# A change to a kernel

A Trainium2 kernel in raw Bass. Each change is traced through the code before it is run; then its result is given, and at the end why.

## The inputs

The reference program's inputs, by name, type and shape:

~~~text
L0_attn_hidden_states: float32 [32, 256, 128]
L0_attn_Wq: float32 [128, 128]
L0_attn_Wk: float32 [128, 128]
L0_attn_Wv: float32 [128, 128]
L0_attn_Wg: float32 [128, 128]
L0_attn_Wo: float32 [128, 128]
L0_attn_lepe_w: float32 [128, 1, 5]
L0_attn_lepe_b: float32 [128]
L0_ffn_W: float32 [128, 128]
L0_ffn_Wp: float32 [32, 128]
L0_ffn_bp: float32 [32]
L0_ffn_sim: float32 [32, 4]
L0_ffn_temp: float32 [1]
L0_ffn_Wd0: float32 [1, 128]
L0_ffn_Wu0: float32 [128, 1]
L0_ffn_Wd1: float32 [2, 128]
L0_ffn_Wu1: float32 [128, 2]
L0_ffn_Wd2: float32 [4, 128]
L0_ffn_Wu2: float32 [128, 4]
L0_ffn_Wd3: float32 [8, 128]
L0_ffn_Wu3: float32 [128, 8]
L1_attn_W: float32 [128, 384]
L1_attn_b: float32 [384]
L1_ffn_w_gate: float32 [16, 128]
L1_ffn_w1_e: float32 [16, 64, 128]
L1_ffn_w3_e: float32 [16, 64, 128]
L1_ffn_w2_e: float32 [16, 128, 64]
L1_ffn_w1_s: float32 [128, 128]
L1_ffn_w3_s: float32 [128, 128]
L1_ffn_w2_s: float32 [128, 128]
~~~

## The kernel

This version passes the check below. Parts that the changes do not touch are left out, as marked.

~~~python
from contextlib import ExitStack
import numpy as np
import concourse.bass as bass
from concourse import mybir
ALU = mybir.AluOpType
ACT = mybir.ActivationFunctionType
AX = mybir.AxisListType
F32 = mybir.dt.float32
F32R = mybir.dt.float32r
BF16 = mybir.dt.bfloat16
P = 128
SEQ = 256
TILES = 4
BLOCK = TILES * P
# ... lines 15 to 20 left out
EXPERTS, GROUPS, EF = 16, 4, 64
CHUNKS = EXPERTS * EF // P
UNITS = P // EXPERTS
KV = P + HEADS
LOGITS = PROJ + len(RANKS)
ALLCH = CHUNKS + 1
# ... lines 27 to 31 left out
WEIGHT_COLS = {}
CONST_COLS = {}
def _place(table, parts):
    at = 0
# ... lines 36 to 39 left out
N_WEIGHT = _place(WEIGHT_COLS, [("w1", ALLCH * P), ("w3", ALLCH * P), ("qk", 2 * P), ("g", P), ("v", P), ("base", P),
                                ("proj", PROJ), ("logit", len(RANKS)), ("down", RANK_PAD), ("cq", P), ("ck", P),
                                ("cv", P), ("gate", EXPERTS)])
W_LATE, W_SPLIT = WEIGHT_COLS["w3"][1], WEIGHT_COLS["v"][1]
W_SMALL = WEIGHT_COLS["down"][1] - WEIGHT_COLS["proj"][0]
N_CONST = _place(CONST_COLS, [("w2", ALLCH * P), ("sel_exp", CHUNKS * P), ("ident", P), ("wo", P), ("cos", BLOCK),
# ... lines 46 to 51 left out
C_LATE = CONST_COLS["sel_exp"][1]
# ... lines 53 to 57 left out
        self.sem, self.per = sem, per
    def at(self, n, k=None):
        return n * self.per + (self.per if k is None else k)
def started(n):
    return not (isinstance(n, int) and n == 0)
def build(nc, x_dram, weight_dram, whole_dram, out_dram):
# ... lines 64 to 72 left out
    with ExitStack() as ctx:
        def sb(name, shape, dt=F32):
            return ctx.enter_context(nc.sbuf_tensor(name, shape, dt))
        def sig(name, per=1):
            return Signal(ctx.enter_context(nc.semaphore(name)), per)
        bank = [ctx.enter_context(nc.psum_tensor(f"bank{i}", [P, BLOCK], F32)) for i in range(8)]
# ... lines 79 to 88 stand in the diff
        def lo(name, a=0, b=None):
            lo_, up_ = WEIGHT_COLS[name]
# ... lines 91 to 105 stand in the diff
        clamp_t = sb("clamp_t", [P, 1])
        escale = sb("escale", [P, 1])
# ... lines 108 to 114 left out
        xT = [sb(f"x{k}T", [P, BLOCK]) for k in range(4)]
# ... lines 116 to 122 left out
        qk = sb("qk", [P, TILES, 2 * P])
# ... lines 124 to 159 left out
        first = sb("first", [P, TILES, 4])
# ... lines 161 to 193 left out
        place = sb("place", [P, TILES, EXPERTS])
        tied = sb("tied", [P, TILES, EXPERTS])
        chosen = sb("chosen", [P, TILES, EXPERTS])
        wsel = sb("wsel", [P, TILES, EXPERTS])
        wsum = sb("wsum", [P, TILES])
        wsum_e = sb("wsum_e", [P, TILES])
        winv = sb("winv", [P, TILES])
        comb = sb("comb", [P, TILES, P])
# ... lines 202 to 208 stand in the diff
        p_xT = [sig(f"p_x{k}T") for k in range(4)]
        a_xT = [sig(f"a_x{k}T") for k in range(4)]
        a_x0h, g_x0l, a_x3h, g_x3l = sig("a_x0h"), sig("g_x0l"), sig("a_x3h"), sig("g_x3l")
        p_qk, p_v, p_g, p_kv = sig("p_qk", 2), sig("p_v"), sig("p_g"), sig("p_kv")
        p_qT, p_vT, p_num = sig("p_qT"), sig("p_vT"), sig("p_num", SEQS)
        p_aT, p_y = sig("p_aT"), sig("p_y")
        v_rope, g_qk, a_v, a_g = sig("v_rope", 6), sig("g_qk", 2), sig("a_v"), sig("a_g")
        v_kv, a_qT, a_vT, a_tap, v_conv = sig("v_kv"), sig("a_qT"), sig("a_vT", SEQS), sig("a_tap"), sig("v_conv", TAPS - 1)
# ... lines 217 to 224 left out
        p_small, p_dnT, p_up = sig("p_small"), sig("p_dnT"), sig("p_up")
        B_NORM2, B_LOGITS = 4, 7
        v_b, g_b, a_b, v_down, a_dnT = sig("v_b", 13), sig("g_b"), sig("a_b"), sig("v_down", len(RANKS) + 2), sig("a_dnT")
        g_x2b, a_small = sig("g_x2b"), sig("a_small")
        p_cq, p_ck, p_cv, p_s, p_pT, p_av = sig("p_cq"), sig("p_ck"), sig("p_cv"), sig("p_s", 2), sig("p_pT", 2), sig("p_av")
        a_cq, a_ck, a_cv, v_max, a_exp, a_pT, v_rinv = (sig("a_cq"), sig("a_ck"), sig("a_cv"), sig("v_max", 4),
                                                        sig("a_exp", 4), sig("a_pT", 2), sig("v_rinv"))
        R_MASKED, R_TOP = 13, 17
# ... lines 233 to 251 stand in the diff
                sp.wait_ge(v_res[0].sem, v_res[0].at(n))
                nc.sync.dma_start(x_in[:, half], x_view[n + 2]).then_inc(x_ld[half].sem, 16)
# ... lines 254 to 267 left out
        def _(pe):
            mm = nc.tensor.matmul
            def mm3(out, wh, wl, mh, ml):
                mm(out, wh, mh, start=True, stop=False)
                mm(out, wh, ml, start=False, stop=False)
                return mm(out, wl, mh, start=False, stop=True)
            def tile(ap, t):
                return ap[:, t * P:(t + 1) * P]
            def transpose_tiles(out, src, eye, parts=P):
# ... lines 277 to 285 stand in the diff
            pe.wait_ge(setup_v.sem, 7)
            mm(A1[:, 0:4], const("wp", PROJ), sim_s[:], start=True, stop=True)
            mm(B0[:, 0:4], const("bprep", PROJ), sim_s[:], start=True, stop=True).then_inc(setup_p.sem, 1)
            pe.wait_ge(setup_v.sem, 12)
            pe.wait_ge(setup_a.sem, 4)
            def a_xT_(n, half, load):
                pe.wait_ge(x_ld[half].sem, x_ld[half].at(load))
                if started(n):
                    pe.wait_ge(v_mix.sem, v_mix.at(n - 1))
                transpose_tiles(A0, lambda t: x_in[:, half, t], ident).then_inc(p_xT[0].sem, 1)
            def a_vT_(n):
                pe.wait_ge(g_x0l.sem, g_x0l.at(n))
                if started(n):
                    pe.wait_ge(v_res[0].sem, v_res[0].at(n - 1))
                mm3(A1[:], hi("v"), lo("v"), x0T_hi[:], x0T_lo[:]).then_inc(p_vT.sem, 1)
            def a_qk(n):
                for h, b in ((0, A0), (1, A1)):
                    if h == 1:
                        pe.wait_ge(a_vT.sem, a_vT.at(n))
                    for i in range(2):
# ... lines 306 to 309 left out
                        last = mm(out, xl, hi("qk"), start=False, stop=True)
                    last.then_inc(p_qk.sem, 1)
# ... lines 312 to 314 left out
            def a_kv(n):
                pe.wait_ge(g_qk.sem, g_qk.at(n))
                pe.wait_ge(a_v.sem, a_v.at(n))
                for s in range(SEQS):
                    for i in range(2):
                        last = mm(A1[:, s * SEQ:s * SEQ + KV], qk[:, 2 * s + i, P:2 * P], v_one[:, 2 * s + i, :],
                           start=i == 0, stop=i == 1)
                last.then_inc(p_kv.sem, 1)
            def a_v_(n):
                pe.wait_ge(a_cent.sem, a_cent.at(n))
                pe.wait_ge(v_rope.sem, v_rope.at(n))
                transpose_tiles(A1, lambda t: tile(v_cent, t), ident).then_inc(p_v.sem, 1)
            def a_qT_(n):
                pe.wait_ge(a_g.sem, a_g.at(n))
                transpose_tiles(A0, lambda t: qk[:, t, 0:P], ident).then_inc(p_qT.sem, 1)
            def a_num_(n):
                pe.wait_ge(a_qT.sem, a_qT.at(n))
                pe.wait_ge(v_kv.sem, v_kv.at(n))
                for s, b in ((0, A0), (1, A1)):
                    for i in range(2):
                        last = mm(b[:, i * SEQ:i * SEQ + KV], tile(qT, 2 * s + i), kv_m[:, s, :], start=True, stop=True)
                    last.then_inc(p_num.sem, 1)
# ... lines 337 to 339 left out
            def a_out(n):
                pe.wait_ge(g_oT.sem, g_oT.at(n))
                for t in range(TILES):
                    last = mm(tile(A1, t), tile(oT, t), const("wo"), start=True, stop=True)
                last.then_inc(p_y.sem, 1)
            def b_xT(n):
                pe.wait_ge(v_x1.sem, v_x1.at(n))
                if started(n):
                    pe.wait_ge(a_pT.sem, a_pT.at(n - 1, 1))
# ... lines 349 to 358 stand in the diff
                transpose_tiles(B0, lambda t: down_x[:, t].rearrange("p a r -> p (a r)"), ident, parts=3 * SUB).then_inc(p_dnT.sem, 1)
            def b_up(n):
                pe.wait_ge(a_dnT.sem, a_dnT.at(n))
                if started(n):
                    pe.wait_ge(a_ez.sem, a_ez.at(n - 1))
                for t in range(TILES):
                    mm(tile(B1, t), tile(xT[1], t), raw("base"), start=True, stop=False)
                    last = mm(tile(B1, t), tile(downT, t), up_x[:], start=False, stop=True)
                last.then_inc(p_up.sem, 1)
            def c_xT(n):
                pe.wait_ge(a_x2.sem, a_x2.at(n))
                transpose_tiles(B0, lambda t: x2[:, t], ident).then_inc(p_xT[2].sem, 1)
            def c_project(n):
                pe.wait_ge(a_xT[2].sem, a_xT[2].at(n))
                mm(B1[:], raw("cq"), xT[2][:], start=True, stop=True).then_inc(p_cq.sem, 1)
                mm(B0[:], raw("ck"), xT[2][:], start=True, stop=True).then_inc(p_ck.sem, 1)
            def c_value(n):
                pe.wait_ge(a_cq.sem, a_cq.at(n))
                for t in range(TILES):
                    last = mm(tile(B1, t), tile(xT[2], t), raw("cv"), start=True, stop=True)
                last.then_inc(p_cv.sem, 1)
            def c_scores(n):
                pe.wait_ge(a_ck.sem, a_ck.at(n))
                for s, b in ((0, B0), (1, B1)):
# ... lines 383 to 390 left out
                    mm(b[:, 2 * P:3 * P], q1, k1, start=False, stop=True).then_inc(p_s.sem, 1)
            def c_pT(n):
                for s, b in ((0, B0), (1, B1)):
                    pe.wait_ge(a_exp.sem, a_exp.at(n, 2 * s + 2))
                    for i in range(3):
                        last = nc.tensor.transpose(b[:, i * P:(i + 1) * P], prob[:, s, i * P:(i + 1) * P], ident)
                    last.then_inc(p_pT.sem, 1)
            def c_av(n):
                pe.wait_ge(a_pT.sem, a_pT.at(n))
                for s in range(SEQS):
                    mm(tile(B1, 2 * s), probT[:, s, 0:P], cv[:, 2 * s], start=True, stop=True)
                    mm(tile(B1, 2 * s + 1), probT[:, s, P:2 * P], cv[:, 2 * s], start=True, stop=False)
                    last = mm(tile(B1, 2 * s + 1), probT[:, s, 2 * P:3 * P], cv[:, 2 * s + 1], start=False, stop=True)
                last.then_inc(p_av.sem, 1)
            def r_xT(n, odd):
                pe.wait_ge(g_x3.sem, g_x3.at(n))
                transpose_tiles(B1, lambda t: x3[odd][:, t], ident).then_inc(p_xT[3].sem, 1)
            def r_gate(n):
                pe.wait_ge(a_x3h.sem, a_x3h.at(n))
                for t in range(TILES):
                    last = mm(B1[:, t * EXPERTS:(t + 1) * EXPERTS], tile(xT[3], t), raw("gate"), start=True, stop=True)
                last.then_inc(p_gate.sem, 1)
            def d_cT(n):
                pe.wait_ge(v_r.sem, v_r.at(n))
                if started(n):
                    pe.wait_ge(v_hid.sem, v_hid.at(n - 1))
                transpose_tiles(CB, lambda t: comb[:, t], ident).then_inc(p_cT.sem, 1)
            def d_hidden(n, odd, c):
                xh, xl = x3T_hi[odd], x3T_lo[odd]
                if c == 0:
                    pe.wait_ge(g_x3l.sem, g_x3l.at(n))
                if c > 0 or started(n):
                    pe.wait_ge(a_silu.sem, a_silu.at(n, c))
                w = c * P, (c + 1) * P
                mm3(GB[:], hi("w1", *w), lo("w1", *w), xh[:], xl[:]).then_inc(p_G.sem, 1)
                if c > 0 or started(n):
# ... lines 427 to 440 stand in the diff
            def turn(i, odd, load=None):
                a, b, c, d, e = live(i), live(i - 1), live(i - 2), live(i - 3), live(i - 4)
                if d: d_hidden(i - 3, 1 - odd, 0)
                if a: a_xT_(i, odd, load)
                if c: c_scores(i - 2)
                if d: d_cT(i - 3)
                if a: a_vT_(i)
                if e: d_yT(i - 4)
                if d: d_hidden(i - 3, 1 - odd, 1)
                if c: c_pT(i - 2)
                if a: a_qk(i)
                if c: c_av(i - 2)
                if b: b_xT(i - 1)
                if a: a_g_(i)
                if d: d_down(i - 3, 0)
                if b: b_small(i - 1)
                if d: d_hidden(i - 3, 1 - odd, 2)
                if a: a_v_(i)
                if d: d_down(i - 3, 1)
                if d: d_hidden(i - 3, 1 - odd, 3)
                if d: d_down(i - 3, 2)
                if a: a_kv(i)
                if a: a_qT_(i)
                if d: d_hidden(i - 3, 1 - odd, 4)
                if c: r_xT(i - 2, odd)
                if d: d_down(i - 3, 3)
                if a: a_num_(i)
                if d: d_hidden(i - 3, 1 - odd, 5)
                if c: r_gate(i - 2)
                if b: b_dnT(i - 1)
                if d: d_down(i - 3, 4)
                if b: b_up(i - 1)
                if d: d_hidden(i - 3, 1 - odd, 6)
                if a: a_aT(i)
                if d: d_down(i - 3, 5)
                if d: d_hidden(i - 3, 1 - odd, 7)
                if d: d_down(i - 3, 6)
                if d: d_hidden(i - 3, 1 - odd, 8)
                if d: d_down(i - 3, 7)
                if b: c_xT(i - 1)
                if a: a_out(i)
                if b: c_project(i - 1)
                if d: d_down(i - 3, 8)
                if b: c_value(i - 1)
# ... lines 485 to 491 stand in the diff
                turn(2 * k + LEAD + 1, 1, k + LEAD // 2)
# ... lines 493 to 495 left out
        def _(act):
            fn = nc.scalar.activation
            act.wait_ge(k_in.sem, 16)
            act.wait_ge(setup_v.sem, 2)
            fn(escale[:], clamp_t[:], ACT.Exp).then_inc(setup_a.sem, 1)
# ... lines 501 to 507 stand in the diff
                act.wait_ge(late_in.sem, LATE_LOADS * 16)
# ... lines 509 to 514 stand in the diff
            def b_layer_norm(n):
                act.wait_ge(g_ln[1].sem, g_ln[1].at(n))
                for t in range(TILES):
                    fn(x2[:, t, :], res[1][:, t, :], ACT.Identity, scale=rstd[1][:, t:t + 1],
                       bias=shift[:, t:t + 1]).then_inc(a_x2.sem, 1)
            def x0_hi(n):
                act.wait_ge(p_xT[0].sem, p_xT[0].at(n))
                fn(x0T_hi[:], A0[:], ACT.Copy).then_inc(a_x0h.sem, 1)
                fn(xT[0][:], A0[:], ACT.Copy).then_inc(a_xT[0].sem, 1)
            def a_v_(n):
                act.wait_ge(p_v.sem, p_v.at(n))
                fn(v_one[:, :, 0:P], A1[:].rearrange("p (t d) -> p t d", t=TILES), ACT.Copy).then_inc(a_v.sem, 1)
            def a_g_(n):
                act.wait_ge(p_g.sem, p_g.at(n))
                fn(gT[:], A0[:], ACT.Copy).then_inc(a_g.sem, 1)
            def a_qT_(n):
                act.wait_ge(p_qT.sem, p_qT.at(n))
                fn(qT[:], A0[:], ACT.Copy).then_inc(a_qT.sem, 1)
            def a_vT_(n):
                act.wait_ge(p_vT.sem, p_vT.at(n))
                for s in range(SEQS):
                    fn(vT[:, s, 2:2 + SEQ], A1[:, s * SEQ:(s + 1) * SEQ], ACT.Identity,
                       accum_out=v_sum[:, s:s + 1]).then_inc(a_vT.sem, 1)
                act.wait_ge(a_vT.sem, a_vT.at(n))
                fn(neg_mean[:], v_sum[:], ACT.Copy, scale=-1.0 / SEQ).then_inc(a_mean.sem, 1)
                act.wait_ge(a_mean.sem, a_mean.at(n))
                for s in range(SEQS):
                    fn(v_cent[:, s * SEQ:(s + 1) * SEQ], vT[:, s, 2:2 + SEQ], ACT.Identity,
                       bias=neg_mean[:, s:s + 1]).then_inc(a_cent.sem, 1)
# ... lines 544 to 546 left out
            def b_exp(n):
                act.wait_ge(v_b.sem, v_b.at(n, B_LOGITS))
                fn(lg_e[:], lg_s[:], ACT.Exp).then_inc(a_b.sem, 1)
            def b_small(n):
                act.wait_ge(p_small.sem, p_small.at(n))
                fn(small[:].rearrange("p t c -> p (t c)"), B0[:, 0:TILES * W_SMALL], ACT.Copy).then_inc(a_small.sem, 1)
            def b_dnT(n):
                act.wait_ge(p_dnT.sem, p_dnT.at(n))
                fn(downT[:], B0[0:3 * SUB, :], ACT.Copy).then_inc(a_dnT.sem, 1)
            def c_qkv(n):
                act.wait_ge(p_cq.sem, p_cq.at(n))
                fn(cqT[:], B1[:], ACT.Identity, scale=C_SCALE, bias=bcq_s[:]).then_inc(a_cq.sem, 1)
                act.wait_ge(p_ck.sem, p_ck.at(n))
                fn(ckT[:], B0[:], ACT.Identity, bias=const("bck")).then_inc(a_ck.sem, 1)
                act.wait_ge(p_cv.sem, p_cv.at(n))
                fn(cv[:].rearrange("p t d -> p (t d)"), B1[:], ACT.Copy).then_inc(a_cv.sem, 1)
# ... lines 563 to 569 left out
            def c_pT(n):
                for s, b in ((0, B0), (1, B1)):
                    act.wait_ge(p_pT.sem, p_pT.at(n, s + 1))
                    fn(probT[:, s, :], b[:, 0:3 * P], ACT.Copy).then_inc(a_pT.sem, 1)
            def r_hi(n, odd):
                act.wait_ge(p_xT[3].sem, p_xT[3].at(n))
                fn(xT[3][:], B1[:], ACT.Copy).then_inc(a_xT[3].sem, 1)
                fn(x3T_hi[odd][:], B1[:], ACT.Copy).then_inc(a_x3h.sem, 1)
            def r_exp(n):
                act.wait_ge(p_gate.sem, p_gate.at(n))
                fn(ez[:], B1[:, 0:TILES * EXPERTS], ACT.Exp, scale=-1.0).then_inc(a_ez.sem, 1)
            def d_silu(n, c):
                act.wait_ge(p_G.sem, p_G.at(n, c + 1))
# ... lines 583 to 588 stand in the diff
            def turn(i, odd):
                a, b, c, d, e = live(i), live(i - 1), live(i - 2), live(i - 3), live(i - 4)
                if d: d_silu(i - 3, 0)
                if a: x0_hi(i)
                if c: c_exp(i - 2)
# ... lines 594 to 619 stand in the diff
                    split_late()
                turn(i, i % 2)
# ... lines 622 to 627 left out
        def _(dve):
            tt, ts, stt, red = (nc.vector.tensor_tensor, nc.vector.tensor_scalar, nc.vector.scalar_tensor_tensor,
                                nc.vector.tensor_reduce)
            dve.wait_ge(k_in.sem, 16)
            sim = const("sim", PROJ)
            tt(sim_sq[:], sim, sim, ALU.mult).then_inc(setup_v.sem, 1)
            ts(clamp_t[:], const("temp"), CLAMP_MAX, None, ALU.min).then_inc(setup_v.sem, 1)
            nc.vector.tensor_copy(ident_b[:], ident).then_inc(setup_v.sem, 1)
            nc.vector.tensor_copy(causal_b[:], const("causal")).then_inc(setup_v.sem, 1)
            dve.wait_ge(setup_p.sem, 1)
            ts(sim_n2[:], A0[0:PROJ, 0:4], 1e-24, None, ALU.max).then_inc(setup_v.sem, 1)
            nc.vector.memset(down_x[:], 0.0).then_inc(setup_v.sem, 1)
            dve.wait_ge(setup_g.sem, 2)
            dve.wait_ge(setup_a.sem, 1)
# ... lines 642 to 651 stand in the diff
            dve.wait_ge(setup_g.sem, 2 + 3)
            dve.wait_ge(setup_v.sem, 12)
            def split_late():
                dve.wait_ge(late_in.sem, LATE_LOADS * 16)
                dve.wait_ge(setup_a.sem, 4 + 4)
# ... lines 657 to 662 stand in the diff
                return ap.rearrange("p (t d) -> p t d", t=TILES)
            def per_tile(ap, w=4):
# ... lines 665 to 667 left out
            def a_rope(n):
                half = HD // 2
                for h, b in ((0, A0), (1, A1)):
# ... lines 671 to 673 left out
                    tt(out[:, :, 0:half], src[:, :, half:HD], sin[:, :, 0:half], ALU.mult).then_inc(v_rope.sem, 1)
                    tt(out[:, :, half:HD], src[:, :, 0:half], sin[:, :, half:HD], ALU.mult).then_inc(v_rope.sem, 1)
# ... lines 676 to 682 stand in the diff
                return b[:].rearrange("p (t c) -> p t c", t=2)
            def a_den(n):
                for s, b in ((0, A0), (1, A1)):
# ... lines 686 to 695 left out
            def a_mix(n):
# ... lines 697 to 699 left out
                for s in range(SEQS):
                    stt(mixT[:, s * SEQ:(s + 1) * SEQ], A0[:, s * SEQ:(s + 1) * SEQ], neg_mean[:, s:s + 1], conv[:, s],
                        ALU.subtract, ALU.add).then_inc(v_mix.sem, 1)
# ... lines 703 to 706 left out
            def a_layer_norm(n):
                dve.wait_ge(g_ln[0].sem, g_ln[0].at(n))
                for t in range(TILES):
                    ts(x1[:, t, :], res[0][:, t, :], mean[0][:, t:t + 1], rstd[0][:, t:t + 1],
                       ALU.subtract, ALU.mult).then_inc(v_x1.sem, 1)
            def a_res(n, half):
                dve.wait_ge(p_y.sem, p_y.at(n))
                tt(res[0][:], x_in[:, half], tiles(A1[:]), ALU.add).then_inc(v_res[0].sem, 1)
                norm_stats(0, n)
            def b_norm(n, part):
                bb = lambda k: dve.wait_ge(v_b.sem, v_b.at(n, k))
                if part == 0:
                    dve.wait_ge(a_small.sem, a_small.at(n))
                    tt(proj_b[:], small[:, :, 0:LOGITS], all_tiles(b_logit[:], LOGITS), ALU.add).then_inc(v_b.sem, 1)
                if part == 1:
                    bb(1)
                    tt(proj_sq[:], proj_b[:, :, 0:PROJ], proj_b[:, :, 0:PROJ], ALU.mult).then_inc(v_b.sem, 1)
                    bb(2)
                    red(proj_n2[:], proj_sq[:], AX.X, ALU.add).then_inc(v_b.sem, 1)
                    bb(3)
                    ts(proj_n2c[:], proj_n2[:], 1e-24, None, ALU.max).then_inc(v_b.sem, 1)
            def b_logits(n):
# ... lines 729 to 734 left out
                tt(lg_s[:], lg[:], per_tile(lg_max[:]), ALU.subtract).then_inc(v_b.sem, 1)
            def b_first(n):
                bb = lambda k: dve.wait_ge(v_b.sem, v_b.at(n, k))
                bb(7)
                stt(cand[:], lg_s[:], 0.0, all_tiles(const("order")), ALU.is_equal, ALU.mult).then_inc(v_b.sem, 1)
                bb(8)
                red(cand_max[:], cand[:], AX.X, ALU.max).then_inc(v_b.sem, 1)
                bb(9)
                tt(first[:], cand[:], per_tile(cand_max[:]), ALU.is_equal).then_inc(v_b.sem, 1)
            def b_weigh(n):
# ... lines 745 to 750 left out
                tt(ret[:], first[:], per_tile(lw_max[:]), ALU.mult).then_inc(v_b.sem, 1)
# ... lines 752 to 762 left out
            def conv_tap(n, j):
                taps = const("taps")
                if j == 1:
                    dve.wait_ge(a_tap.sem, a_tap.at(n))
                else:
                    dve.wait_ge(v_conv.sem, v_conv.at(n, j - 1))
                stt(conv[:], vT[:, :, j:j + SEQ], taps[:, j:j + 1], conv[:], ALU.mult, ALU.add).then_inc(v_conv.sem, 1)
            def r_groups(r, part):
# ... lines 771 to 793 left out
                if part == 4:
# ... lines 795 to 797 left out
                    tt(g_diff[:], gscore[:].unsqueeze(2).broadcast_to(spread), gscore[:].unsqueeze(3).broadcast_to(spread),
                       ALU.subtract).then_inc(v_r.sem, 1)
                    rr(8)
                    stt(groups(g_tie[:]), groups(g_diff[:]), 0.0, all_tiles(const("before"), GROUPS * GROUPS),
                        ALU.is_equal, ALU.mult).then_inc(v_r.sem, 1)
# ... lines 803 to 812 left out
            def b_res(n):
                dve.wait_ge(p_up.sem, p_up.at(n))
                tt(res[1][:], x1[:], tiles(B1[:]), ALU.add).then_inc(v_res[1].sem, 1)
                norm_stats(1, n)
# ... lines 817 to 831 left out
            def r_combine(n):
# ... lines 833 to 848 left out
                tt(place[:], count[:], per_tile(n_above[:], EXPERTS), ALU.add).then_inc(v_r.sem, 1)
# ... lines 850 to 862 left out
                each = [P, TILES, EXPERTS, UNITS]
                tt(comb[:].rearrange("p t (e r) -> p t e r", r=UNITS), wsel[:].unsqueeze(3).broadcast_to(each),
                   winv[:].unsqueeze(2).unsqueeze(3).broadcast_to(each), ALU.mult).then_inc(v_r.sem, 1)
            def d_gu(n, c):
                dve.wait_ge(a_silu.sem, a_silu.at(n, c + 1))
                dve.wait_ge(p_U.sem, p_U.at(n, c + 1))
# ... lines 869 to 881 stand in the diff
                    dve.wait_ge(g_cent.sem, g_cent.at(n - 1))
                dve.wait_ge(p_yT.sem, p_yT.at(n))
                tt(res[3][:], x3[odd][:], tiles(YB[:]), ALU.add).then_inc(v_res[3].sem, 1)
                norm_stats(3, n)
            def turn(i, odd):
                a, b, c, d, e = live(i), live(i - 1), live(i - 2), live(i - 3), live(i - 4)
                if c: c_max(i - 2)
                if d: d_gu(i - 3, 0)
                if d: d_hid(i - 3, 0)
                if e: d_res(i - 4, odd)
                if b: a_layer_norm(i - 1)
                if a: a_rope(i)
                if c: c_res(i - 2)
                if d: d_gu(i - 3, 1)
                if d: d_hid(i - 3, 1)
                if b: b_norm(i - 1, 0)
                if d: d_gu(i - 3, 2)
                if b: b_norm(i - 1, 1)
                if d: d_hid(i - 3, 2)
                if d: d_gu(i - 3, 3)
                if a: a_kv(i)
                if b: b_logits(i - 1)
                if d: d_hid(i - 3, 3)
                if a: conv_tap(i, 1)
                if d: d_gu(i - 3, 4)
                if b: b_first(i - 1)
                if b: b_weigh(i - 1)
                if d: d_hid(i - 3, 4)
                if a: conv_tap(i, 2)
                if a: conv_tap(i, 3)
                if d: d_gu(i - 3, 5)
                if a: conv_tap(i, 4)
                if a: a_den(i)
                if a: a_att(i)
                if c: r_groups(i - 2, 0)
                if d: d_hid(i - 3, 5)
                if c: r_groups(i - 2, 1)
                if b: b_res(i - 1)
                if d: d_gu(i - 3, 6)
                if a: a_mix(i)
                if c: r_groups(i - 2, 2)
                if d: d_hid(i - 3, 6)
                if c: r_groups(i - 2, 3)
                if d: d_gu(i - 3, 7)
                if d: d_hid(i - 3, 7)
                if c: r_groups(i - 2, 4)
                if d: d_gu(i - 3, 8)
                if a: a_res(i, odd)
                if c: r_combine(i - 2)
            for i in range(LEAD):
                if i == 1:
# ... lines 933 to 940 left out
        def _(pool):
            tt = nc.gpsimd.tensor_tensor
            pool.wait_ge(k_in.sem, 16)
            nc.gpsimd.memset(v_one[:, :, P:KV], 1.0).then_inc(setup_g.sem, 1)
            pool.wait_ge(setup_v.sem, 5)
# ... lines 946 to 958 left out
            def ln_of(k, n):
# ... lines 960 to 978 left out
            def b_norm(n):
                pool.wait_ge(v_b.sem, v_b.at(n, B_NORM2))
                tt(proj_rn[:], proj_n2c[:], const("neg_half"), ALU.pow).then_inc(g_b.sem, 1)
# ... lines 982 to 984 left out
            def x0_lo(n):
                pool.wait_ge(a_x0h.sem, a_x0h.at(n))
                pool.wait_ge(a_xT[0].sem, a_xT[0].at(n))
                tt(x0T_lo[:], xT[0][:], x0T_hi[:].bitcast(F32), ALU.subtract).then_inc(g_x0l.sem, 1)
            def x3_lo(n, odd):
                pool.wait_ge(a_xT[3].sem, a_xT[3].at(n))
                pool.wait_ge(a_x3h.sem, a_x3h.at(n))
                tt(x3T_lo[odd][:], xT[3][:], x3T_hi[odd][:].bitcast(F32), ALU.subtract).then_inc(g_x3l.sem, 1)
            def c_norm(n, odd):
                pool.wait_ge(g_ln[2].sem, g_ln[2].at(n))
# ... lines 995 to 1000 stand in the diff
                pool.wait_ge(g_cent.sem, g_cent.at(n))
                if started(n):
                    pool.wait_ge(x_st.sem, x_st.at(n - 1))
# ... lines 1004 to 1021 stand in the diff
                turn(2 * k + LEAD, 0)
                turn(2 * k + LEAD + 1, 1)
# ... lines 1024 to 1041 left out
    c["before"] = np.tile((g[None, :] < g[:, None]).reshape(1, -1), (P, 1))
# ... lines 1043 to 1057 left out
def kernel(**inputs):
# ... lines 1059 to 1065 left out
    down = np.concatenate([moe("w2_e").transpose(0, 2, 1).reshape(EXPERTS * EF, P), moe("w2_s").T], axis=0)
# ... lines 1067 to 1076 left out
    whole = _constants()
# ... lines 1078 to 1096 left out
~~~

## The check

Each version is built for the chip and then run in the instruction-level simulator with its race detector on. The run must end, and the outputs must be finite and agree with the reference within bounds. A version can fail by a data race, a semaphore race, a deadlock, NaN or inf, wrong values, a read of memory that it has not written, or a refusal by the build. The simulator fills memory that was never written with NaN and refuses most reads of bytes that still belong to an earlier tile.

## Change 1, to the kernel above

~~~diff
--- before.py
+++ after.py
@@ -79,10 +79,17 @@
         GB, UB, CB, YB = bank[0:4]
         A0, A1 = bank[4:6]
         B0, B1 = bank[6:8]
-        w_raw = sb("w_raw", [P, N_WEIGHT])
+        with ExitStack() as early:
+            w_stage = early.enter_context(nc.sbuf_tensor("w_stage", [P, W_LATE], F32))
+            w2_stage = early.enter_context(nc.sbuf_tensor("w2_stage", [P, ALLCH * P], F32))
+        w2_hi = sb("w2_hi", [P, ALLCH * P], F32R)
+        w2_lo = sb("w2_lo", [P, ALLCH * P], F32R)
+        hid_hi = sb("hid_hi", [P, 2, BLOCK], F32R)
+        yT = sb("yT", [P, BLOCK])
+        w_raw = sb("w_raw", [P, N_WEIGHT - W_LATE])
         w_hi = sb("w_hi", [P, W_SPLIT], F32R)
         w_lo = sb("w_lo", [P, W_SPLIT], F32R)
-        whole = sb("whole", [P, N_CONST])
+        whole = sb("whole", [P, N_CONST - C_LATE])
         def hi(name, a=0, b=None):
             lo_, up_ = WEIGHT_COLS[name]
             return w_hi[:, lo_ + a:(up_ if b is None else lo_ + b)]
@@ -91,15 +98,17 @@
             return w_lo[:, lo_ + a:(up_ if b is None else lo_ + b)]
         def by_unit(name):
             a, b = WEIGHT_COLS[name]
-            return w_raw[:, a:a + CHUNKS * P].rearrange("p (e c r) -> p c e r", e=EXPERTS, r=UNITS)
+            return w_stage[:, a:a + CHUNKS * P].rearrange("p (e c r) -> p c e r", e=EXPERTS, r=UNITS)
         def routed(ap):
             return ap[:, 0:CHUNKS * P].rearrange("p (c e r) -> p c e r", e=EXPERTS, r=UNITS)
         def shared(name):
             a, b = WEIGHT_COLS[name]
-            return w_raw[:, a + CHUNKS * P:b]
+            return w_stage[:, a + CHUNKS * P:b]
         def const(name, parts=P):
             a, b = CONST_COLS[name]
-            return whole[0:parts, a:b]
+            return whole[0:parts, a - C_LATE:b - C_LATE]
+        def raw(name, last=None):
+            return w_raw[:, WEIGHT_COLS[name][0] - W_LATE:WEIGHT_COLS[last or name][1] - W_LATE]
         ident = const("ident")
         ident_b = sb("ident_b", [P, P], BF16)
         causal_b = sb("causal_b", [P, P], BF16)
@@ -202,7 +211,7 @@
         silu = sb("silu", [P, 2, BLOCK])
         gu = sb("gu", [P, 2, BLOCK])
         hid = sb("hid", [P, 2, BLOCK])
-        yT = sb("yT", [P, BLOCK])
+        hid_lo = sb("hid_lo", [P, 2, BLOCK], F32R)
         w_in, k_in, late_in, x_st = sig("w_in"), sig("k_in"), sig("late_in"), sig("x_st", 16)
         x_ld = [sig(f"x_ld{i}", 16) for i in range(2)]
         setup_v, setup_a, setup_p, setup_g = sig("setup_v"), sig("setup_a"), sig("setup_p"), sig("setup_g")
@@ -233,19 +242,20 @@
         p_gate, a_ez, v_r, p_cT = sig("p_gate"), sig("a_ez"), sig("v_r", 29), sig("p_cT")
         p_G, p_U, p_w2, p_yT = sig("p_G", ALLCH), sig("p_U", ALLCH), sig("p_w2", ALLCH), sig("p_yT")
         a_silu, v_gu, v_hid, a_y = sig("a_silu", ALLCH), sig("v_gu", ALLCH), sig("v_hid", CHUNKS), sig("a_y")
+        a_hidh, g_hidl = sig("a_hidh", ALLCH), sig("g_hidl", ALLCH)
         block = ctx.enter_context(nc.Block())
         @block.sync
         def _(sp):
-            nc.sync.dma_start(whole[:, C_LATE:], whole_dram[:, C_LATE:]).then_inc(k_in.sem, 16)
+            nc.sync.dma_start(whole[:], whole_dram[:, C_LATE:]).then_inc(k_in.sem, 16)
             nc.sync.dma_start(x_in[:, 0], x_view[0]).then_inc(x_ld[0].sem, 16)
-            nc.sync.dma_start(w_raw[:, W_LATE:], weight_dram[:, W_LATE:]).then_inc(w_in.sem, 16)
+            nc.sync.dma_start(w_raw[:], weight_dram[:, W_LATE:]).then_inc(w_in.sem, 16)
             nc.sync.dma_start(x_in[:, 1], x_view[1]).then_inc(x_ld[1].sem, 16)
-            nc.sync.dma_start(w_raw[:, 0:W_LATE], weight_dram[:, 0:W_LATE]).then_inc(late_in.sem, 16)
+            nc.sync.dma_start(w_stage[:], weight_dram[:, 0:W_LATE]).then_inc(late_in.sem, 16)
             a, b = CONST_COLS["w2"]
-            nc.sync.dma_start(whole[:, a + CHUNKS * P:b], whole_dram[:, a + CHUNKS * P:b]).then_inc(late_in.sem, 16)
+            nc.sync.dma_start(w2_stage[:, CHUNKS * P:], whole_dram[:, a + CHUNKS * P:b]).then_inc(late_in.sem, 16)
             for e in range(EXPERTS):
                 rows, cols = e * EF % P, a + e * EF // P * P
-                nc.sync.dma_start(whole[e * UNITS:(e + 1) * UNITS, a:a + CHUNKS * P].rearrange("p (c d) -> p c d", d=P),
+                nc.sync.dma_start(w2_stage[e * UNITS:(e + 1) * UNITS, 0:CHUNKS * P].rearrange("p (c d) -> p c d", d=P),
                                   whole_dram[rows:rows + EF, cols:cols + P].rearrange("(c r) d -> r c d", r=UNITS)
                                   ).then_inc(late_in.sem, 16)
             def load_after(n, half):
@@ -277,9 +287,6 @@
                 for t in range(TILES):
                     last = nc.tensor.transpose(out[0:parts, t * P:(t + 1) * P], src(t), eye)
                 return last
-            def raw(name, a=0, b=None):
-                first, end = WEIGHT_COLS[name]
-                return w_raw[:, first + a:(end if b is None else first + b)]
             pe.wait_ge(k_in.sem, 16)
             pe.wait_ge(setup_v.sem, 1)
             mm(A0[0:PROJ, 0:4], const("ones", PROJ)[:, 0:PROJ], sim_sq[:], start=True, stop=True).then_inc(setup_p.sem, 1)
@@ -349,10 +356,9 @@
                 transpose_tiles(B0, lambda t: x1[:, t], ident).then_inc(p_xT[1].sem, 1)
             def b_small(n):
                 pe.wait_ge(a_xT[1].sem, a_xT[1].at(n))
-                a, b = WEIGHT_COLS["proj"][0], WEIGHT_COLS["down"][1]
-                w = b - a
+                w = W_SMALL
                 for t in range(TILES):
-                    last = mm(B0[:, t * w:(t + 1) * w], tile(xT[1], t), w_raw[:, a:b], start=True, stop=True)
+                    last = mm(B0[:, t * w:(t + 1) * w], tile(xT[1], t), raw("proj", "down"), start=True, stop=True)
                 last.then_inc(p_small.sem, 1)
             def b_dnT(n):
                 pe.wait_ge(v_down.sem, v_down.at(n))
@@ -427,14 +433,13 @@
                     pe.wait_ge(v_gu.sem, v_gu.at(n, c))
                 mm3(UB[:], hi("w3", *w), lo("w3", *w), xh[:], xl[:]).then_inc(p_U.sem, 1)
             def d_down(n, c):
-                if c < CHUNKS:
-                    pe.wait_ge(v_hid.sem, v_hid.at(n, c + 1))
-                else:
-                    pe.wait_ge(v_gu.sem, v_gu.at(n))
+                pe.wait_ge(g_hidl.sem, g_hidl.at(n, c + 1))
                 if c == 0 and started(n):
                     pe.wait_ge(v_res[3].sem, v_res[3].at(n - 1))
-                a = CONST_COLS["w2"][0] + c * P
-                mm(YB[:], whole[:, a:a + P], hid[:, c % 2], start=c == 0, stop=c == CHUNKS).then_inc(p_w2.sem, 1)
+                wh, wl = tile(w2_hi, c), tile(w2_lo, c)
+                mm(YB[:], wh, hid_hi[:, c % 2], start=c == 0, stop=False)
+                mm(YB[:], wh, hid_lo[:, c % 2], start=False, stop=False)
+                mm(YB[:], wl, hid_hi[:, c % 2], start=False, stop=c == CHUNKS).then_inc(p_w2.sem, 1)
             def d_yT(n):
                 pe.wait_ge(a_y.sem, a_y.at(n))
                 transpose_tiles(YB, lambda t: tile(yT, t), ident).then_inc(p_yT.sem, 1)
@@ -485,7 +490,7 @@
             for i in range(LEAD):
                 if i == 3:
                     pe.wait_ge(late_in.sem, LATE_LOADS * 16)
-                    pe.wait_ge(setup_v.sem, 12 + 4)
+                    pe.wait_ge(setup_v.sem, 12 + 5)
                 turn(i, i % 2, i // 2)
             with pe.Fori(0, loops) as k:
                 turn(2 * k + LEAD, 0, k + LEAD // 2)
@@ -501,7 +506,7 @@
             fn(bcq_s[:], const("bcq"), ACT.Copy, scale=C_SCALE).then_inc(setup_a.sem, 1)
             fn(up_x[:], const("up", 3 * SUB), ACT.Copy).then_inc(setup_a.sem, 1)
             act.wait_ge(w_in.sem, 16)
-            fn(w_hi[:, W_LATE:], w_raw[:, W_LATE:W_SPLIT], ACT.Copy).then_inc(setup_a.sem, 1)
+            fn(w_hi[:, W_LATE:], raw("qk", "v"), ACT.Copy).then_inc(setup_a.sem, 1)
             act.wait_ge(setup_a.sem, 4)
             act.wait_ge(setup_v.sem, 12)
             def split_late():
@@ -509,6 +514,8 @@
                 for name in ("w1", "w3"):
                     fn(routed(hi(name)), by_unit(name), ACT.Copy).then_inc(setup_a.sem, 1)
                     fn(hi(name, CHUNKS * P), shared(name), ACT.Copy).then_inc(setup_a.sem, 1)
+                act.wait_ge(setup_v.sem, 12 + 4)
+                fn(w2_hi[:], w2_stage[:], ACT.Copy).then_inc(setup_a.sem, 1)
             def copy_xT(n, k, b):
                 act.wait_ge(p_xT[k].sem, p_xT[k].at(n))
                 fn(xT[k][:], b[:], ACT.Copy).then_inc(a_xT[k].sem, 1)
@@ -583,6 +590,16 @@
                 if c > 1 or started(n):
                     act.wait_ge(v_gu.sem, v_gu.at(n, max(c - 1, 0)))
                 fn(silu[:, c % 2], GB[:], ACT.Silu).then_inc(a_silu.sem, 1)
+            def d_hi(n, c):
+                if c < CHUNKS:
+                    act.wait_ge(v_hid.sem, v_hid.at(n, c + 1))
+                else:
+                    act.wait_ge(v_gu.sem, v_gu.at(n))
+                if c == 0 and isinstance(n, int) and n == 0:
+                    act.wait_ge(setup_v.sem, 12 + 5)
+                if c > 1 or started(n):
+                    act.wait_ge(p_w2.sem, p_w2.at(n, max(c - 1, 0)))
+                fn(hid_hi[:, c % 2], hid[:, c % 2], ACT.Copy).then_inc(a_hidh.sem, 1)
             def d_y(n):
                 act.wait_ge(p_w2.sem, p_w2.at(n))
                 fn(yT[:], YB[:], ACT.Copy).then_inc(a_y.sem, 1)
@@ -594,26 +611,35 @@
                 if a: a_vT_(i)
                 if c: c_pT(i - 2)
                 if d: d_silu(i - 3, 1)
+                if d: d_hi(i - 3, 0)
                 if b: copy_xT(i - 1, 1, B0)
                 if a: a_g_(i)
                 if b: b_small(i - 1)
                 if d: d_silu(i - 3, 2)
+                if d: d_hi(i - 3, 1)
                 if a: a_v_(i)
                 if a: a_tap0(i)
                 if d: d_silu(i - 3, 3)
+                if d: d_hi(i - 3, 2)
                 if a: a_qT_(i)
                 if d: d_silu(i - 3, 4)
+                if d: d_hi(i - 3, 3)
                 if b: b_exp(i - 1)
                 if c: r_hi(i - 2, odd)
                 if d: d_silu(i - 3, 5)
+                if d: d_hi(i - 3, 4)
                 if c: r_exp(i - 2)
                 if b: b_dnT(i - 1)
                 if d: d_silu(i - 3, 6)
+                if d: d_hi(i - 3, 5)
                 if d: d_silu(i - 3, 7)
+                if d: d_hi(i - 3, 6)
                 if b: b_layer_norm(i - 1)
                 if d: d_silu(i - 3, 8)
+                if d: d_hi(i - 3, 7)
                 if b: copy_xT(i - 1, 2, B0)
                 if b: c_qkv(i - 1)
+                if d: d_hi(i - 3, 8)
                 if d: d_y(i - 3)
             for i in range(LEAD):
                 if i == 1:
@@ -642,10 +668,9 @@
             stt(sim_s[:], sim, escale[0:PROJ, 0:1], sim_rn[:], ALU.mult, ALU.mult).then_inc(setup_v.sem, 1)
             dve.wait_ge(w_in.sem, 16)
             dve.wait_ge(setup_a.sem, 4)
-            tt(w_lo[:, W_LATE:], w_raw[:, W_LATE:W_SPLIT], w_hi[:, W_LATE:].bitcast(F32), ALU.subtract).then_inc(setup_v.sem, 1)
+            tt(w_lo[:, W_LATE:], raw("qk", "v"), w_hi[:, W_LATE:].bitcast(F32), ALU.subtract).then_inc(setup_v.sem, 1)
             dve.wait_ge(setup_p.sem, 2)
-            a, b = WEIGHT_COLS["logit"]
-            nc.vector.tensor_copy(w_raw[:, a:b], A1[:, 0:4]).then_inc(setup_v.sem, 1)
+            nc.vector.tensor_copy(raw("logit"), A1[:, 0:4]).then_inc(setup_v.sem, 1)
             nc.vector.tensor_copy(b_logit[:, PROJ:LOGITS], B0[:, 0:4]).then_inc(setup_v.sem, 1)
             nc.vector.tensor_copy(b_logit[:, 0:PROJ], const("bp")).then_inc(setup_v.sem, 1)
             tt(up_x[SUB:2 * SUB], const("up")[SUB:2 * SUB], up_x[SUB:2 * SUB].bitcast(F32), ALU.subtract).then_inc(setup_v.sem, 1)
@@ -657,6 +682,9 @@
                 for name in ("w1", "w3"):
                     tt(routed(lo(name)), by_unit(name), routed(hi(name).bitcast(F32)), ALU.subtract).then_inc(setup_v.sem, 1)
                     tt(lo(name, CHUNKS * P), shared(name), hi(name, CHUNKS * P).bitcast(F32), ALU.subtract).then_inc(setup_v.sem, 1)
+                dve.wait_ge(setup_v.sem, 12 + 4)
+                dve.wait_ge(setup_a.sem, 4 + 5)
+                tt(w2_lo[:], w2_stage[:], w2_hi[:].bitcast(F32), ALU.subtract).then_inc(setup_v.sem, 1)
             def heads(ap):
                 return ap.rearrange("p (h d) -> p h d", d=HD)
             def tiles(ap):
@@ -676,7 +704,7 @@
             def a_kv(n):
                 dve.wait_ge(p_kv.sem, p_kv.at(n))
                 kv = A1[:].rearrange("p (s c) -> p s c", s=SEQS)
-                first, end = CONST_COLS["hmask"][0], CONST_COLS["hmask8"][1]
+                first, end = CONST_COLS["hmask"][0] - C_LATE, CONST_COLS["hmask8"][1] - C_LATE
                 mask = whole[:, first:end].unsqueeze(1).broadcast_to([P, SEQS, KV])
                 tt(kv_m[:], kv[:, :, 0:KV], mask, ALU.mult).then_inc(v_kv.sem, 1)
             def by_tile(b):
@@ -869,13 +897,13 @@
                 if c < CHUNKS:
                     tt(gu[:, c % 2], silu[:, c % 2], UB[:], ALU.mult).then_inc(v_gu.sem, 1)
                 else:
-                    dve.wait_ge(p_w2.sem, p_w2.at(n, c - 1))
+                    dve.wait_ge(g_hidl.sem, g_hidl.at(n, c - 1))
                     tt(hid[:, c % 2], silu[:, c % 2], UB[:], ALU.mult).then_inc(v_gu.sem, 1)
             def d_hid(n, c):
                 dve.wait_ge(v_gu.sem, v_gu.at(n, c + 1))
                 dve.wait_ge(p_cT.sem, p_cT.at(n))
                 if c > 1 or started(n):
-                    dve.wait_ge(p_w2.sem, p_w2.at(n, max(c - 1, 0)))
+                    dve.wait_ge(g_hidl.sem, g_hidl.at(n, max(c - 1, 0)))
                 tt(hid[:, c % 2], gu[:, c % 2], CB[:], ALU.mult).then_inc(v_hid.sem, 1)
             def d_res(n, odd):
                 if started(n):
@@ -995,6 +1023,11 @@
                 tt(x3[odd][:], res[2][:], mean[2][:].unsqueeze(2).broadcast_to([P, TILES, P]), ALU.subtract).then_inc(g_x3.sem, 1)
                 pool.wait_ge(g_x3.sem, g_x3.at(n, 1))
                 tt(x3[odd][:], x3[odd][:], rstd[2][:].unsqueeze(2).broadcast_to([P, TILES, P]), ALU.mult).then_inc(g_x3.sem, 1)
+            def d_lo(n, c):
+                pool.wait_ge(a_hidh.sem, a_hidh.at(n, c + 1))
+                if c > 1 or started(n):
+                    pool.wait_ge(p_w2.sem, p_w2.at(n, max(c - 1, 0)))
+                tt(hid_lo[:, c % 2], hid[:, c % 2], hid_hi[:, c % 2].bitcast(F32), ALU.subtract).then_inc(g_hidl.sem, 1)
             def e_norm(n):
                 pool.wait_ge(g_ln[3].sem, g_ln[3].at(n))
                 tt(centered[:], res[3][:], mean[3][:].unsqueeze(2).broadcast_to([P, TILES, P]), ALU.subtract).then_inc(g_cent.sem, 1)
@@ -1004,18 +1037,27 @@
                 tt(x4[:], centered[:], rstd[3][:].unsqueeze(2).broadcast_to([P, TILES, P]), ALU.mult).then_inc(g_x4.sem, 1)
             def turn(i, odd):
                 a, b, c, d, e = live(i), live(i - 1), live(i - 2), live(i - 3), live(i - 4)
+                if d: d_lo(i - 3, 0)
                 if a: x0_lo(i)
+                if d: d_lo(i - 3, 1)
                 if a: a_rope(i)
                 if c: ln_of(2, i - 2)
+                if d: d_lo(i - 3, 2)
                 if b: b_norm(i - 1)
+                if d: d_lo(i - 3, 3)
                 if c: c_norm(i - 2, odd)
+                if d: d_lo(i - 3, 4)
                 if c: x3_lo(i - 2, odd)
+                if d: d_lo(i - 3, 5)
                 if b: ln_of(1, i - 1)
+                if d: d_lo(i - 3, 6)
                 if a: a_gate(i)
+                if d: d_lo(i - 3, 7)
                 if e: ln_of(3, i - 4)
                 if b: x2_bias(i - 1)
                 if a: ln_of(0, i)
                 if e: e_norm(i - 4)
+                if d: d_lo(i - 3, 8)
             for i in range(LEAD):
                 turn(i, i % 2)
             with pool.Fori(0, loops) as k:
~~~

### Trace

1. Hunks, in order.
- Buffers: `w_stage` [P, W_LATE] and `w2_stage` [P, 1152] are allocated in an `early` stack that closes; then come `w2_hi`, `w2_lo`, `hid_hi`, `yT`, and smaller `w_raw` and `whole`.
- Helpers: `by_unit` and `shared` read `w_stage`; `const` shifts by C_LATE; `raw` moves outward and shifts by W_LATE.
- `hid_lo` is added; `yT` is moved.
- Semaphores `a_hidh` and `g_hidl`, 9 per unit.
- Sync: DMA targets become the new tensors.
- PE: old `raw` removed; `b_small` uses `raw("proj", "down")`; `d_down` becomes three matmuls into YB behind `g_hidl`; the setup wait becomes 12 + 5.
- ACT: `w_hi` source renamed; `w2_hi` split; `d_hi` added and placed nine times in `turn`.
- DVE: `w2_lo` split; the logit copy and mask slice shifted; `d_gu` and `d_hid` wait `g_hidl` in place of `p_w2`.
- Pool: `d_lo` added and placed nine times in `turn`.

2. Does reuse of the staging bytes corrupt anything? ALLCH = 16*64/128 + 1 = 9, so W_LATE = 2*1152 = 2304 columns and the stages total 3456. If freed bytes are handed out again in order, `w2_hi` covers 0–1152 (staged w1), `w2_lo` 1152–2304 (staged w3), `hid_hi` 2304–3328 (most of `w2_stage`), `yT` 3328–3840. The `w2_hi` write follows `act.wait_ge(setup_v.sem, 12 + 4)`, by which the four DVE reads of `w_stage` are complete, and those followed `setup_a` 8, so ACT's own reads are done too. `w2_lo` follows `setup_v` 16 and `setup_a` 9. `d_hi(0, 0)` waits `setup_v` 17, after both readers of `w2_stage`. `yT` is written after `p_w2`, later still. This closes.

3. Indices. `raw("qk", "v")` is columns 0 to W_SPLIT - W_LATE of `w_raw`, the width of `w_hi[:, W_LATE:]`. The DMA fills `w_raw[:]` from `weight_dram[:, W_LATE:]`, so columns agree. The `hmask` slice is shifted by C_LATE on both ends. `w2` lies below C_LATE and is now read only through `w2_stage`. The load count is still 1 + 1 + 16. Space: dropped 2304 from `w_raw` plus C_LATE (1152 + 1024 = 2176) from `whole`, added 2304 + 1024 + 1024; a shrink of 128 columns, taking w2 and `sel_exp` as the first constants.

4. Are the slots of `hid`, `hid_hi` and `hid_lo` guarded? Chunk 2 of unit 0: DVE waits `g_hidl` 1, so the Pool subtract of chunk 0 is done, and it came after ACT's read of `hid[:, 0]`. `d_hi(0, 2)` waits `p_w2` 1, so PE is finished with `hid_hi[:, 0]`. `d_lo(0, 2)` waits the same. Chunk 8: `d_gu` waits `g_hidl.at(n, 7)`, which covers chunk 6. Unit 1, chunk 0: waits 9, which covers chunk 8 of unit 0. No race here.

5. Operands. `d_down` multiplies F32R by F32R with start only at c = 0 and stop only on the last matmul of c = 8, in bank YB. GpSimd reads and writes only SBUF, as the Trainium skill's PSUM page demands. The subtract has the same form as `x0_lo`. Legal.

6. Queue orders around the new calls. The Trainium skill's PSUM page says the ScalarE and GpSimd queues are strict FIFO, and its tensor engine page says matmuls start and complete in program order; the waits stand in each engine's stream. Lists for turn i:
ACT: `d_silu(i-3,0)`, `x0_hi(i)`, `c_exp(i-2)`, `a_vT_(i)`, `c_pT(i-2)`, `d_silu(i-3,1)`, `d_hi(i-3,0)`, ...
Pool: `d_lo(i-3,0)`, `x0_lo(i)`, `d_lo(i-3,1)`, ...
PE: `d_hidden 0`, `a_xT_(i)`, `c_scores`, `d_cT`, `a_vT_(i)`, `d_yT`, `d_hidden 1`, ...
The question: can Pool's first call finish before anything that depends on its second?

7. Follow i = 3 (n = 0 for d, unit 3 for a). Pool begins the turn with `pool.wait_ge(a_hidh.sem, a_hidh.at(n, c + 1))`, value 1. The first increment of `a_hidh` comes from ACT's `d_hi(0, 0)`. On ACT that stands behind `a_vT_(3)`, which begins `act.wait_ge(p_vT.sem, p_vT.at(n))`, value 4. The fourth increment of `p_vT` comes from PE's `a_vT_(3)`, which begins `pe.wait_ge(g_x0l.sem, g_x0l.at(n))`, value 4. The only increment of `g_x0l` is in Pool's `x0_lo`; three have happened in turns 0 to 2, and the fourth is `x0_lo(3)`, queued behind `d_lo(0, 0)`.
So Pool waits on ACT, ACT on PE, PE on Pool. The cycle holds for every schedule.

8. Can some other increment break it? `g_x0l` is incremented in no other printed line, `p_vT` only in PE's `a_vT_`, `a_hidh` only in `d_hi`. Earlier turns have d dead or contribute only lower counts. In turns 0 to 2 `d_lo` is not issued, so they run. The body of `live` is left out; even if turn 3 lacked a or d, the loop turns `2 * k + LEAD` run the steady pipeline with the same lists: there `a_hidh.at(n, 1)` = 9n + 1 needs `d_hi(n, 0)`, behind `a_vT_(n + 3)`. The cycle repeats there.

9. The remaining placements, briefly. Pool's `d_lo(1)` before `a_rope(i)` waits on ACT's `d_hi(1)`, which follows `copy_xT(i-1, 1)`, `a_g_(i)` and `b_small(i-1)`; the left-out body of PE's `a_g_` decides whether that is a second hang, so no claim is made. Step 7 does not depend on it.

10. Weighing. Staging reuse, indices, slot guards and operand legality all close. The three-engine wait is certain on every schedule and is met in the first turn that has both unit i and unit i-3 in flight, before any output of the new down projection exists. Nothing printed earlier races or reads unwritten bytes. The forecast is a hang.

Verdict before the run: it deadlocks (chance of passing: 3 in 100).

### Result

The version deadlocked.

~~~text
DeadlockException: Deadlock detected!
simulate(): machine quiescent with 24 timeline(s) still parked — deadlock:
  core 0 I-2484: parked on SemWait { wait: SyncWait { sync_type: semaphore, id: 127, ant_name: Some("p_vT"), wait_mode: sem_ge_imm, wait_value: Some(4), wait_reg: None }, receive_overhead_ns: 8 }
  core 0 I-3718: parked on SemWait { wait: SyncWait { sync_type: semaphore, id: 122, ant_name: Some("p_qk"), wait_mode: sem_ge_imm, wait_value: Some(7), wait_reg: None }, receive_overhead_ns: 7 }
[cut]
~~~

## Trying a fix

Step 7 found it: `p_vT` parked at 4 is ACT's `a_vT_(3)`; `p_qk` 7 is downstream; the message is cut. Pool needs `x0_lo`, and safely `a_rope`, before `d_lo`. Same slip: `d_hi` 8 stands behind `c_qkv`, whose `p_cv` follows `d_down` 8; it must precede.

~~~diff
--- before.py
+++ after.py
@@ -638,7 +638,7 @@
                 if d: d_silu(i - 3, 8)
                 if d: d_hi(i - 3, 7)
+                if d: d_hi(i - 3, 8)
                 if b: copy_xT(i - 1, 2, B0)
                 if b: c_qkv(i - 1)
-                if d: d_hi(i - 3, 8)
                 if d: d_y(i - 3)
             for i in range(LEAD):
@@ -1038,8 +1038,8 @@
             def turn(i, odd):
                 a, b, c, d, e = live(i), live(i - 1), live(i - 2), live(i - 3), live(i - 4)
+                if a: x0_lo(i)
+                if a: a_rope(i)
                 if d: d_lo(i - 3, 0)
-                if a: x0_lo(i)
                 if d: d_lo(i - 3, 1)
-                if a: a_rope(i)
                 if c: ln_of(2, i - 2)
                 if d: d_lo(i - 3, 2)
~~~

`x0_lo(3)` now releases PE before Pool waits for `a_hidh`. `d_hi` 8 needs `v_gu` 9 and `p_w2` 7, both obtainable before `c_qkv`, so `d_down` 8 and then `c_value` can run. Counts, slot guards and space stay the same. The remaining risks are a wait in a left-out body such as `ln_of` or `a_gate`, and a fault in the staging reuse that the hang hid. A pass is likely. Chance of passing: 85 in 100.

The patched version passed the check.

The run confirms that both reorderings together end in a passing check; it was not run on a chip. No run tested either hunk alone. Step 7's cycle is cured. `a_rope` ahead of `d_lo` 0 adds order that step 7 does not need; a place between `d_lo` 0 and `d_lo` 1 would already guard against what PE's left-out `a_g_` body may wait for. "it must precede" is too strong: PE's `d_down` 8 could instead go after `c_value`. The line that waits for `p_qk` 7 is left out, but its producer is printed: PE's `a_qk(3)`, which stands behind `a_vT_(3)`, so that wait is downstream.

## Why change 1 failed

An in-order queue must not park on a wait whose producer chain needs an instruction queued behind that wait. This follows from the code and from the strict FIFO queues of ScalarE and GpSimd on the Trainium skill's PSUM page. Before the change, Pool had no call of the d units' down path to park on, and `d_down` waited for DVE directly.

The second hang, by the code, is between ACT and PE through Pool. ACT's `c_qkv` ends on `p_cv`, which PE's `c_value` raises behind `d_down` 8. That waits for `g_hidl` at chunk 8, which Pool raises after ACT's `d_hi` 8, queued behind `c_qkv`. The same rule covers it, and before the change `d_down` 8 needed only `v_gu`, whose `d_silu` 8 already stood ahead of `c_qkv`.

No order of completion can satisfy either ring of waits, so a chip would hang as well (not run).

The trace in hindsight. Step 7 decided it, and it holds. Recounted: W_LATE 2304, C_LATE 2176, 4480 columns dropped against 4352 added, `w_stage` readers done by `setup_v` 16.

The failing result settles step 8's doubt about `live` for turn 3. Step 2 assumed that freed bytes are handed out again in order; the pass fits that but does not show the addresses. Step 9 rested on the left-out body of PE's `a_g_` and claimed nothing. The runs do not settle it, since in the patched version Pool's `a_rope(i)` precedes every `d_lo`. Step 9 stopped at that placement and missed the one that the printed lines decide: `d_hi` 8 behind `c_qkv` on ACT.

To carry over. When a stage that hops between engines is added to interleaved in-order queues, take each new wait and walk back through what its producer is queued behind on its own engine; check whether that chain needs an instruction queued after the new wait, in the first turn where both units are live. Do this for the last chunk too, after the first cycle is found.
